# A change to a kernel

A Trainium2 kernel in raw Bass. Each change is traced through the code before it is run; then its result is given, and at the end why.

## The inputs

From the reference program:

~~~python
kernel_name = 'mk_vit_tower_d1_tok_img1024_r4_5d6909'
~~~

The reference program's inputs, by name, type and shape:

~~~text
x: float32 [16, 3, 96, 96]
L0_tok_W: float32 [768, 256]
L0_tok_b: float32 [256]
L0_tok_class_token: float32 [1, 1, 256]
L0_tok_pos_emb: float32 [1, 37, 256]
L0_attn_w_qkv: float32 [256, 768]
L0_attn_w_o: float32 [256, 256]
L0_ffn_w_queries: float32 [256, 256]
L0_ffn_keys: float32 [4, 128, 2, 32]
L0_ffn_down_embed: float32 [4096, 256]
L0_ffn_up_embed: float32 [4096, 256]
L0_ffn_w_gate: float32 [512, 256]
L0_ffn_w_up: float32 [512, 256]
L0_ffn_w_down: float32 [256, 512]
~~~

## The kernel

This version passes the check below. Parts that the changes do not touch are left out, as marked.

~~~python
import concourse.bass as bass
from concourse import mybir
from contextlib import ExitStack
F32 = mybir.dt.float32
F16 = mybir.dt.float16
F32R = mybir.dt.float32r
BF16 = mybir.dt.bfloat16
U32 = mybir.dt.uint32
ALU = mybir.AluOpType
ACT = mybir.ActivationFunctionType
AX = mybir.AxisListType
B, CIN, IMG, PATCH = 16, 3, 96, 16
SIDE = IMG // PATCH
D = 256
S = SIDE * SIDE + 1
T = B * S
KC_TOK = CIN * PATCH * PATCH // 128
DC = D // 128
H, DK = 16, 16
HP = 128 // DK
PER = 111 // S
GROUPS = [(b, min(PER, B - b)) for b in range(0, B, PER)]
ROWS = PER * S
FULL = B // PER
LEFT = B - FULL * PER
PAIRS = H // 2
FH, NK, FN, TOPK = 4, 128, 32, 8
SLOTS = FH * TOPK
E = 4096
EX = E // NK
INTER = 512
IC = INTER // 128
Q = 4
TT = 32
TILES = -(-T // 128)
TP = TILES * 128
BANK = 512
HALF = T // 2
ACT_HEADS = (1, 3, 5)
POOL_HEADS = (0, 2, 4)
SEGS = [4, 4, 6, 6, 12]
ROUND = 8
RING = 4
EPS = 1e-5
WSCALE = float(2 ** 14)
NEG = -1e30
C_ID = 0
C_COS = C_ID + 128
C_SIN = C_COS + S
C_CAUSAL = C_SIN + S
C_HEAD = C_CAUSAL + S
C_PAR = C_HEAD + HP
C_IOTA = C_PAR + 2 * DK
C_ALL = C_IOTA + 128
def valid(j):
    return min(TT, (T - j * 128) // Q)
def vit_tower(nc, x, w_tok, b_tok, cls_tok, pos, w_qkv, w_o, w_queries, keys, down_e, up_e,
              w_gate, w_up, w_down, consts, out):
    ctx = ExitStack()
    with ctx:
        def sb(name, shape, dt=F32):
            return ctx.enter_context(nc.sbuf_tensor(name, shape, dt))
        def sem(name):
            return ctx.enter_context(nc.semaphore(name))
        con = sb("con", [128, C_ALL])
        ident = con[:, C_ID:C_ID + 128]
        ident_h = sb("ident_h", [128, 128], BF16)
        ident_r = sb("ident_r", [128, 128], F32R)
        causal_h = sb("causal_h", [128, S], BF16)
        slot_a_words = RING * 2 * Q * EX * ROUND // 2
        w_words = DC * D + 2 * FH * NK + 2 * DC * INTER + 2 * TP
        late = sb("late", [128, max(slot_a_words, w_words)])
        A = late[:, 0:slot_a_words].bitcast(F16).rearrange("p (i a q x t) -> p i a q x t", i=RING, a=2, q=Q, x=EX)
        w_at = [0]
        def late_part(*dims):
            width = dims[0] * dims[1]
            w_at[0] += width
            return late[:, w_at[0] - width:w_at[0]].rearrange("p (a b) -> p a b", a=dims[0])
        wqT = late_part(DC, D)
        keysBD = late_part(2, FH * NK).rearrange("p a (h k) -> p a h k", h=FH)
        gateT = late_part(DC, INTER)
        upT = late_part(DC, INTER)
        qT = late_part(2, TP)
        downT = sb("downT", [128, IC, D])
        ue = sb("ue", [128, EX, D])
        rows = sb("rows", [128, TILES * D])
        hnT = rows[:, 0:DC * T].rearrange("p (k t) -> p k t", k=DC)
        resid = rows[:, :].rearrange("p (j d) -> p j d", j=TILES)
        actT = sb("actT", [128, IC, T])
        de = sb("de", [128, 2, 2, D])
        de_hi = sb("de_hi", [128, 2, 2, D], F32R)
        de_lo = sb("de_lo", [128, 2, 2, D], F32R)
        deT = sb("deT", [128, 3, 2, DC, 128], F32R)
        hn_hi = sb("hn_hi", [128, DC, T], F32R)
        hn_lo = sb("hn_lo", [128, DC, T], F32R)
        big = sb("big", [128, EX * T])
        sil = big[:, :].rearrange("p (e t) -> p e t", e=EX)
        at = 0
        def part(width):
            nonlocal at
            at += width
            assert at <= EX * T
            return big[:, at - width:at]
        tok_words = CIN * PATCH * IMG + KC_TOK * (T + D)
        early = part(tok_words)
        x_sb = early[:, 0:CIN * PATCH * IMG].rearrange("p (c r w) -> p c r w", c=CIN, r=PATCH)
        patchT = early[:, CIN * PATCH * IMG:tok_words - KC_TOK * D].rearrange("p (k t) -> p k t", k=KC_TOK)
        wtok = early[:, tok_words - KC_TOK * D:tok_words].rearrange("p (k n) -> p k n", k=KC_TOK)
        kexp = early[:, 0:2 * B * HP * S].rearrange("p (a b h s) -> p a b h s", a=2, b=B, h=HP)
        slot_words = max(14 * D, RING * ROUND * 128 // 2)
        slots = sb("slots", [128, slot_words])
        slots_h = slots[:, :].bitcast(F16)
        R = slots_h[:, 0:RING * ROUND * 128].rearrange("p (i y t) -> p i y t", i=RING, y=128)
        nat = slots[:, 0:14 * D].rearrange("p (a n) -> p a n", n=D)
        wq_nat, gate_nat, up_nat = nat[:, 0:2, :], nat[:, 2:6, :], nat[:, 6:10, :]
        down_nat = slots[:, 10 * D:14 * D].rearrange("p (a n) -> p a n", a=2)
        vT = slots[:, DC * T:3 * DC * T].rearrange("p (k b two s) -> p k b two s", k=DC, b=B, two=2)
        ue_flat = ue[:, :, :].rearrange("p e n -> p (e n)")
        qpad = ue_flat[:, 0:2 * PER * (FULL * ROWS + S)].rearrange("p (a x) -> p a x", a=2)
        vblk = ue_flat[:, 2 * PER * (FULL * ROWS + S):2 * PER * (FULL * ROWS + S) + B * D].rearrange("p (b c) -> p b c", b=B)
        x_re = ue_flat[:, 2 * PER * (FULL * ROWS + S):2 * PER * (FULL * ROWS + S) + CIN * PATCH * IMG].rearrange(
            "p (c w n) -> p c w n", c=CIN, w=SIDE)
        xnT = actT[:, :, :].rearrange("p c t -> p (c t)")[:, 0:DC * T].rearrange("p (k t) -> p k t", k=DC)
        wqkv = part(DC * 3 * D).rearrange("p (k n) -> p k n", k=DC)
        q_left = part(2 * LEFT * S).rearrange("p (a s) -> p a s", a=2)
        wo = part(DC * D).rearrange("p (k n) -> p k n", k=DC)
        posful = part(D)
        addend = part(D)
        h = part(len(GROUPS) * D).rearrange("p (g n) -> p g n", n=D)
        keys_nat = part(FH * 2 * FN).rearrange("p (a h n) -> p a h n", h=FH, a=2)
        pr = part(2 * H * S).rearrange("p (g h s) -> p g h s", g=2, h=H)
        pT = part(2 * PAIRS * ROWS).rearrange("p (g c r) -> p g c r", g=2, c=PAIRS)
        rot_at = at - 2 * H * S - 2 * PAIRS * ROWS
        rot = big[:, rot_at:rot_at + 4 * T].rearrange("p (i t) -> p i t", i=4)
        oT = part(2 * 2 * ROWS).rearrange("p (g a r) -> p g a r", g=2, a=2)
        xn = sb("xn", [128, 2, D])
        stats = sb("stats", [128, 6])
        mv = sb("mv", [128, 2])
        rs = sb("rs", [128, 1])
        veps, nhalf = sb("veps", [128, 1]), sb("nhalf", [128, 1])
        red = sb("red", [128, 3, H])
        top = sb("top", [128, 2, FH, TOPK])
        topi = sb("topi", [128, 2, FH, TOPK], U32)
        topf = sb("topf", [128, 2, FH, TOPK])
        cand = sb("cand", [128, FH, TOPK, TOPK])
        best = sb("best", [128, FH, TOPK])
        besti = sb("besti", [128, FH, TOPK], U32)
        sel = sb("sel", [128, 2, FH, TOPK], U32)
        self_ = sb("self_", [128, 2, FH, TOPK])
        pick = sb("pick", [128, 2, FH, TOPK])
        oneh = sb("oneh", [128, FH, TOPK, TOPK])
        iota_rep = sb("iota_rep", [128, 128, ROUND], F16)
        over = sb("over", [128, FH, TOPK])
        ex = sb("ex", [128, TILES, FH, TOPK])
        den = sb("den", [128, TILES, FH])
        pack = sb("pack", [128, TILES, 4, SLOTS], F16)
        packT = sb("packT", [128, TILES, 4, TT], F16)
        eqx = sb("eqx", [128, 2, EX, ROUND], F16)
        fin = xn
        sg = slots[:, 0:T]
        kT = slots[:, 0:DC * T].rearrange("p (a t) -> p a t", a=DC)
        ps = ctx.enter_context(nc.psum_tensor("ps", [128, 8, 512], F32))
        def flat(bank, width):
            return ps[:, bank:bank + 2, :].rearrange("p a c -> p (a c)")[:, 0:width]
        def halves(tile):
            return tile.rearrange("p (a t) -> p a t", a=2)
        h_dram = nc.dram_tensor("h_scratch", (T, D), F32, kind="Internal").ap()
        ld_con, ld_wtok, ld_pos, ld_bias = sem("ld_con"), sem("ld_wtok"), sem("ld_pos"), sem("ld_bias")
        ld_x = [sem(f"ld_x{c}") for c in range(CIN)]
        ld_qkv, ld_wo, ld_nat, ld_ue = sem("ld_qkv"), sem("ld_wo"), sem("ld_nat"), sem("ld_ue")
        ld_de = [sem("ld_de0"), sem("ld_de1")]
        ld_res, st_h = sem("ld_res"), sem("st_h")
        st_out = [sem("st_out0"), sem("st_out1")]
        var_ready, rstd_ready = sem("var_ready"), sem("rstd_ready")
        dve_chain, act_chain, pool_chain = sem("dve_chain"), sem("act_chain"), sem("pool_chain")
        s_const, s_zero = sem("s_const"), sem("s_zero")
        ld_gated, pe_gated, act_gated = sem("ld_gated"), sem("pe_gated"), sem("act_gated")
        pe_nat, act_nat, re_dve, re_act = sem("pe_nat"), sem("act_nat"), sem("re_dve"), sem("re_act")
        pe_patch, patch_dve, patch_act = sem("pe_patch"), sem("patch_dve"), sem("patch_act")
        pe_emb, xn_ready, pe_xn, xnT_ready = sem("pe_emb"), sem("xn_ready"), sem("pe_xn"), sem("xnT_ready")
        kexp_pool, q_ready, pe_qk, rope_done, kT_ready, kexp_dve, kexp_act = (
            sem("kexp_pool"), sem("q_ready"), sem("pe_qk"), sem("rope_done"), sem("kT_ready"), sem("kexp_dve"), sem("kexp_act"))
        pe_vT, vT_ready, pe_v, v_dve, v_act = sem("pe_vT"), sem("vT_ready"), sem("pe_v"), sem("v_dve"), sem("v_act")
        pe_sc, sc_sub, exp_done, prob_ready = sem("pe_sc"), sem("sc_sub"), sem("exp_done"), sem("prob_ready")
        pe_pT, pT_ready, pe_o, oT_ready, pe_wo = (
            sem("pe_pT"), sem("pT_ready"), sem("pe_o"), sem("oT_ready"), sem("pe_wo"))
        hn_ready, pe_hn, hnT_ready, hn_lo_ready, h_ready = (
            sem("hn_ready"), sem("pe_hn"), sem("hnT_ready"), sem("hn_lo_ready"), sem("h_ready"))
# ... lines 189 to 191 left out
        split_ready = sem("split_ready")
        pe_deT, deT_ready, pe_s, sil_ready = sem("pe_deT"), sem("deT_ready"), sem("pe_s"), sem("sil_ready")
        lg_ready, lg_exp, slots_ready = sem("lg_ready"), sem("lg_exp"), sem("slots_ready")
        eqx_ready, a_pool = sem("eqx_ready"), sem("a_pool")
        pe_p, g_ready, pe_out, fin_ready = sem("pe_p"), sem("g_ready"), sem("pe_out"), sem("fin_ready")
        rounds = [(j, t0, min(ROUND, valid(j) - t0)) for j in range(TILES) for t0 in range(0, valid(j), ROUND)]
        POOL_Q = 2
        NG = len(GROUPS)
        def weigh(engine, i, q):
            j, t0, w = rounds[i]
            own = slice(SLOTS * q, SLOTS * (q + 1))
            return engine.tensor_tensor(
                A[own, i % RING, :, q, :, 0:w],
                eqx[own, i % 2, :, 0:w].unsqueeze(1).broadcast_to([SLOTS, 2, EX, w]),
                packT[own, j, 2:4, t0:t0 + w].unsqueeze(2).broadcast_to([SLOTS, 2, EX, w]), ALU.mult)
        NG_BANKS = 6
        def load_experts(queue, e2):
            queue.dma_start(de[:, e2 % 2, :, :],
                            down_e[e2 * 256:(e2 + 1) * 256, :].rearrange("(a p) n -> p a n", p=128)
                            ).then_inc(ld_de[e2 % 2], 16)
        def load_pixels(queue, c):
            queue.dma_start(x_sb[0:SIDE * B, c].rearrange("p a w -> p (a w)"),
                            x[:, c, :, :].rearrange("b (r a) w -> r b (a w)", r=SIDE)).then_inc(ld_x[c], 16)
        block = ctx.enter_context(nc.Block())
        @block.sync
        def _(sp):
# ... lines 218 to 249 left out
            sp.wait_ge(st_h, 16 * NG)
            sp.wait_ge(pe_s, EX)
            for j in range(TILES):
                r = Q * valid(j)
                sp.dma_start(resid[0:r, j, :], h_dram[j * 128:j * 128 + r, :]).then_inc(ld_res, 16)
            for j in range(TILES):
                r = Q * valid(j)
                sp.wait_ge(fin_ready, j + 1)
                sp.dma_start(out[j * 128:j * 128 + r, :], fin[0:r, j % 2, :]).then_inc(st_out[j % 2], 16)
            for i in range(2):
                sp.wait_ge(st_out[i], 16 * len(range(i, TILES, 2)))
        @block.gpsimd
        def _(pool):
# ... lines 263 to 265 left out
            nc.gpsimd.memset(keysBD[:, :, :, :], 0.0).then_inc(s_zero, 1)
            nc.gpsimd.memset(qT[:, :, (TILES - 1) * 128:TP], 0.0).then_inc(s_zero, 1)
            def rstd(i, gi):
                r = GROUPS[gi][1] * S
                pool.wait_ge(var_ready, i + 1)
                nc.gpsimd.tensor_scalar(veps[0:r, :], mv[0:r, 1:2], EPS, None, ALU.add).then_inc(pool_chain, 1)
                pool.wait_ge(pool_chain, i + 2)
                nc.gpsimd.tensor_tensor(rs[0:r, :], veps[0:r, :], nhalf[0:r, :], ALU.pow).then_inc(rstd_ready, 1)
# ... lines 274 to 281 left out
            for i in range(EX // 2):
# ... lines 283 to 285 left out
                if i >= EX // 2 - 2:
                    pool.wait_ge(pe_sim, 2 * TILES)
                    pool.wait_ge(pe_gu, IC)
                    w = slot_a_words // 2
# ... lines 290 to 303 left out
        def _(act):
# ... lines 305 to 307 left out
            act.wait_ge(ld_con, 16)
            nc.scalar.copy(ident_h[:, :], ident).then_inc(s_const, 1)
            nc.scalar.copy(ident_r[:, :], ident).then_inc(s_const, 1)
            nc.scalar.copy(causal_h[:, :], con[:, C_CAUSAL:C_CAUSAL + S]).then_inc(s_const, 1)
            act.wait_ge(ld_x[CIN - 1], 16)
            for w in range(SIDE):
                nc.scalar.copy(x_re[0:SIDE * B, CIN - 1, w, :].rearrange("p (r n) -> p r n", r=PATCH),
                               x_sb[0:SIDE * B, CIN - 1, :, w * PATCH:(w + 1) * PATCH]).then_inc(re_act, 1)
            act.wait_ge(s_zero, 1)
            for u in range(1, 2 * KC_TOK, 2):
# ... lines 318 to 320 left out
                dst = dst.rearrange("p b (r c) -> p c r b", c=SIDE)[:, 3 * half:3 * half + 3]
                nc.scalar.copy(dst, ps[:, u % 4, 0:3 * SIDE * B].rearrange("p (c r b) -> p c r b", c=3, b=B)
                               ).then_inc(patch_act, 1)
            nc.scalar.copy(iota_rep[:, :, :], con[:, C_IOTA:C_IOTA + 128].unsqueeze(2).broadcast_to([128, 128, ROUND])
                           ).then_inc(s_const, 1)
            def xn_copy(gi):
                b0, n = GROUPS[gi]
                act.wait_ge(pe_xn, gi + 1)
                r = n * S
                nc.scalar.copy(xnT[:, :, b0 * S:b0 * S + r],
                               ps[:, 6 + gi % 2, 0:2 * r].rearrange("p (k t) -> p k t", k=2)).then_inc(xnT_ready, 1)
            for gi in range(NG - 2):
                xn_copy(gi)
            act.wait_ge(pe_nat, 1)
            nc.scalar.copy(wqT[:, :, :].rearrange("p k (a b) -> p (k a) b", a=2),
                           ps[:, 4, :].rearrange("p (a b) -> p a b", a=4)).then_inc(act_nat, 1)
            xn_copy(NG - 2)
            act.wait_ge(pe_nat, 2)
            act.wait_ge(s_zero, 3)
            for hh in range(FH):
                nc.scalar.copy(keysBD[32 * hh:32 * hh + 32, :, hh, :],
                               ps[32 * hh:32 * hh + 32, 5, 0:256].rearrange("p (a b) -> p a b", a=2)
                               ).then_inc(act_nat, 1)
            xn_copy(NG - 1)
            def gated_copy(u):
                act.wait_ge(pe_gated, u + 1)
                src = ps[:, u % 2, :].rearrange("p (a b) -> p a b", a=4)
                if u < 4:
                    dst = (gateT, upT)[u // 2][:, u % 2, :].rearrange("p (a b) -> p a b", a=4)
                else:
                    dst = downT[:, 2 * (u - 4):2 * (u - 4) + 2, :].rearrange("p k (a b) -> p (k a) b", a=2)
                nc.scalar.copy(dst, src).then_inc(act_gated, 1)
            def spread(a):
                act.wait_ge(kT_ready, 2 * (a + 1))
                for hh in ACT_HEADS:
                    nc.scalar.mul(kexp[:, a, :, hh, :], kT[:, a, :].rearrange("p (b s) -> p b s", s=S),
                                  con[:, C_HEAD + hh:C_HEAD + hh + 1]).then_inc(kexp_act, 1)
            spread(0)
            for c in range(DC):
                act.wait_ge(pe_vT, c + 1)
                src = ps[:, 2 * c:2 * c + 2, 0:HALF].rearrange("p a (b s) -> p a b s", s=S)
                for i in range(2):
                    nc.scalar.copy(vT[:, c, :, i, :].rearrange("p (a b) s -> p a b s", a=2), src
                                   ).then_inc(vT_ready, 1)
            spread(1)
            def values(u):
                act.wait_ge(pe_v, u + 1)
                for e in range(2):
                    nc.scalar.mul(
                        vblk[0:2 * S, 2 * u:2 * u + 2, :].rearrange("p b (c e d) -> p (b c) e d", e=2, d=DK)[:, :, e],
                        ps[0:2 * S, 2 + u % 6, :].rearrange("p (c e d) -> p c e d", e=2, d=DK)[:, :, e],
                        con[0:2 * S, C_PAR + e * DK:C_PAR + e * DK + 1]).then_inc(v_act, 1)
            def exponentials(gi):
                r = GROUPS[gi][1] * S
                act.wait_ge(sc_sub, gi + 1)
                nc.scalar.activation(pr[0:r, gi % 2], pr[0:r, gi % 2], ACT.Exp,
                                     scale=DK ** -0.5).then_inc(exp_done, 1)
            def hn_copy(gi):
                b0, n = GROUPS[gi]
                r = n * S
                act.wait_ge(pe_hn, gi + 1)
                for dst in (hnT, hn_hi):
                    nc.scalar.copy(dst[:, :, b0 * S:b0 * S + r],
                                   ps[:, 7, 0:2 * r].rearrange("p (k t) -> p k t", k=2)).then_inc(hnT_ready, 1)
            values(1)
            values(3)
            exponentials(0)
            values(5)
            values(7)
            exponentials(1)
            for gi, (b0, n) in enumerate(GROUPS):
                r = n * S
                act.wait_ge(pe_pT, gi + 1)
                if gi >= 2:
                    act.wait_ge(pe_o, gi - 1)
                nc.scalar.copy(pT[0:2 * S, gi % 2, :, 0:r].rearrange("p (a c) r -> p a c r", a=2),
                               ps[0:2 * S, 2:4, 0:4 * r].rearrange("p a (c r) -> p a c r", c=4)
                               ).then_inc(pT_ready, 1)
                if gi >= NG - 2:
                    gated_copy(3 * (gi - NG + 2))
                act.wait_ge(pe_o, gi + 1)
                if gi >= 2:
                    act.wait_ge(pe_wo, gi - 1)
                nc.scalar.copy(oT[:, gi % 2, :, 0:r],
                               ps[:, 4, 0:256].rearrange("p (a r) -> p a r", a=2)[:, :, 0:r]).then_inc(oT_ready, 1)
                if gi >= NG - 2:
                    gated_copy(3 * (gi - NG + 2) + 1)
                if gi >= 1:
                    hn_copy(gi - 1)
                if gi >= NG - 2:
                    gated_copy(3 * (gi - NG + 2) + 2)
                if gi + 2 < NG:
                    exponentials(gi + 2)
            def deT_copy(e):
                act.wait_ge(pe_deT, e + 1)
                if e >= 3:
                    act.wait_ge(pe_s, e - 2)
                nc.scalar.copy(deT[:, e % 3], ps[:, e % 2, :].bitcast(F32R)
                               .rearrange("p (i k y) -> p i k y", i=2, k=DC)).then_inc(deT_ready, 1)
            deT_copy(0)
            deT_copy(1)
            hn_copy(NG - 1)
            act.wait_ge(s_zero, 4)
            for p in range(2):
                act.wait_ge(pe_q, p + 1)
                nc.scalar.copy(qT[:, p, 0:BANK], ps[:, 2 + 2 * p, :]).then_inc(qT_ready, 1)
                nc.scalar.copy(qT[:, p, BANK:TP].rearrange("p (q t) -> p q t", q=Q)[:, :, 0:valid(TILES - 1)],
                               ps[:, 3 + 2 * p, 0:T - BANK].rearrange("p (q t) -> p q t", q=Q)).then_inc(qT_ready, 1)
            e = 0
            act.wait_ge(st_h, 16 * NG)
            for j, seg in enumerate(SEGS):
                for i in range(seg):
                    if j == TILES - 1 and i == 5:
                        act.wait_ge(lg_ready, TILES)
                        nc.scalar.activation(ex[:, :, :, :], ex[:, :, :, :], ACT.Exp).then_inc(lg_exp, 1)
                    if e + 2 < EX:
                        deT_copy(e + 2)
                    act.wait_ge(pe_s, e + 1)
                    nc.scalar.activation(halves(sil[:, e, :]), ps[:, 2 + 2 * (e % 2):4 + 2 * (e % 2), 0:HALF], ACT.Silu).then_inc(sil_ready, 1)
                    e += 1
                if j < IC:
                    act.wait_ge(pe_gate, j + 1)
                    if j >= 1:
                        act.wait_ge(gu_done, j)
                    nc.scalar.activation(halves(sg), ps[:, 2:4, 0:HALF], ACT.Silu).then_inc(gate_act, 1)
        @block.vector
        def _(dve):
            counts, newest = {}, []
            def chain(ins, then=dve_chain):
                counts[then] = counts.get(then, 0) + 1
                ins.then_inc(then, 1)
                newest[:] = [(then, counts[then])]
            def behind():
                dve.wait_ge(*newest[0])
            norms = [0]
            def norm(rows, src, dst, then):
                norms[0] += 1
                behind()
                chain(nc.vector.bn_stats(stats[0:rows, :], src))
                behind()
                chain(nc.vector.bn_aggr(mv[0:rows, :], stats[0:rows, :]), var_ready)
                dve.wait_ge(rstd_ready, norms[0])
                behind()
                chain(nc.vector.tensor_scalar(dst, src, mv[0:rows, 0:1], rs[0:rows, :],
                                              ALU.subtract, ALU.mult), then)
            for c in range(CIN - 1):
                dve.wait_ge(ld_x[c], 16)
                for w in range(SIDE):
                    chain(nc.vector.tensor_copy(x_re[0:SIDE * B, c, w, :].rearrange("p (r n) -> p r n", r=PATCH),
                                                x_sb[0:SIDE * B, c, :, w * PATCH:(w + 1) * PATCH]), re_dve)
            dve.wait_ge(s_zero, 1)
            for u in range(0, 2 * KC_TOK, 2):
                dve.wait_ge(pe_patch, u + 1)
                kc = u // 2
                dst = patchT[:, kc, :].rearrange("p (b s) -> p b s", s=S)[:, :, 1:]
                dst = dst.rearrange("p b (r c) -> p c r b", c=SIDE)[:, 0:3]
                chain(nc.vector.tensor_copy(dst, ps[:, u % 4, 0:3 * SIDE * B]
                                            .rearrange("p (c r b) -> p c r b", c=3, b=B)), patch_dve)
            dve.wait_ge(ld_pos, 16 * 2)
            chain(nc.vector.tensor_tensor(posful[0:ROWS, :], posful[0:ROWS, :], addend[0:ROWS, :], ALU.add))
            for gi, (b0, n) in enumerate(GROUPS):
                r = n * S
                dve.wait_ge(pe_emb, gi + 1)
                behind()
                chain(nc.vector.tensor_tensor(h[0:r, gi, :], ps[0:r, (4 + gi) % NG_BANKS, 0:D], posful[0:r, :], ALU.add))
                if gi >= 2:
                    dve.wait_ge(pe_xn, gi - 1)
                norm(r, h[0:r, gi, :], xn[0:r, gi % 2, :], xn_ready)
            cosb = con[:, C_COS:C_COS + S].unsqueeze(1).unsqueeze(1).broadcast_to([128, 2, B // 2, S])
            sinb = con[:, C_SIN:C_SIN + S].unsqueeze(1).unsqueeze(1).broadcast_to([128, 2, B // 2, S])
            def rotate(t):
                dve.wait_ge(pe_qk, t + 1)
                for i, (odd, table) in enumerate(((0, cosb), (1, sinb), (0, sinb), (1, cosb))):
                    src = ps[:, 4 * t + odd:4 * t + 4:2, 0:HALF].rearrange("p a (b s) -> p a b s", s=S)
                    behind()
                    chain(nc.vector.tensor_tensor(rot[:, i, :].rearrange("p (a b s) -> p a b s", a=2, s=S),
                                                  src, table, ALU.mult), rope_done if i == 3 else dve_chain)
                behind()
            def pieces(a):
                heads = slice(64 * a, 64 * a + 64)
                return ((heads, slice(0, 64), 0, ALU.subtract), (heads, slice(64, 128), 2, ALU.add))
            rotate(0)
            for a in range(2):
                for src, dst, i, op in pieces(a):
                    chain(nc.vector.tensor_tensor(kT[dst, a, :], rot[src, i, :], rot[src, i + 1, :], op), kT_ready)
            rotate(1)
            dve.wait_ge(s_zero, 2)
            for a in range(2):
                window = qpad[:, a, :].rearrange("p (i x) -> p i x", i=PER)[:, :, 0:FULL * ROWS]
                window = window.rearrange("p i (g r) -> p i g r", g=FULL)[:, :, :, 0:S]
                for src, dst, i, op in pieces(a):
                    v = [rot[src, i + n, 0:FULL * ROWS].rearrange("p (g i s) -> p i g s", i=PER, s=S)
                         for n in range(2)]
                    chain(nc.vector.tensor_tensor(window[dst], v[0], v[1], op), q_ready)
                    chain(nc.vector.tensor_tensor(q_left[dst, a, :], rot[src, i, FULL * ROWS:T],
                                                  rot[src, i + 1, FULL * ROWS:T], op), q_ready)
            behind()
            for a in range(2):
                for hh in range(HP):
                    if hh in ACT_HEADS + POOL_HEADS:
                        continue
                    chain(nc.vector.tensor_scalar(kexp[:, a, :, hh, :], kT[:, a, :].rearrange("p (b s) -> p b s", s=S),
                                                  con[:, C_HEAD + hh:C_HEAD + hh + 1], None, ALU.mult), kexp_dve)
            par = con[0:2 * S, C_PAR:C_PAR + 2 * DK].unsqueeze(1).broadcast_to([2 * S, 2 * PAIRS, 2 * DK])
            def values(u):
                dve.wait_ge(pe_v, u + 1)
                chain(nc.vector.tensor_tensor(
                    vblk[0:2 * S, 2 * u:2 * u + 2, :].rearrange("p b (c d) -> p (b c) d", d=2 * DK),
                    ps[0:2 * S, 2 + u % 6, :].rearrange("p (c d) -> p c d", d=2 * DK), par, ALU.mult), v_dve)
            def softmax_front(gi):
                r = GROUPS[gi][1] * S
                dve.wait_ge(pe_sc, gi + 1)
                if gi >= 2:
                    dve.wait_ge(pe_pT, gi - 1)
                sc = ps[0:r, 0:2, 0:HALF].rearrange("p a (h s) -> p a h s", s=S)
                behind()
                chain(nc.vector.tensor_reduce(red[0:r, 0, :].rearrange("p (a h) -> p a h", a=2), sc, AX.X, ALU.max))
                behind()
                chain(nc.vector.tensor_tensor(pr[0:r, gi % 2].rearrange("p (a h) s -> p a h s", a=2), sc,
                                              red[0:r, 0, :].rearrange("p (a h) -> p a h", a=2).unsqueeze(3)
                                              .broadcast_to([r, 2, HP, S]), ALU.subtract), sc_sub)
            def softmax_back(gi):
                r = GROUPS[gi][1] * S
                dve.wait_ge(exp_done, gi + 1)
                behind()
                chain(nc.vector.tensor_reduce(red[0:r, 1, :], pr[0:r, gi % 2], AX.X, ALU.add))
                behind()
                chain(nc.vector.reciprocal(red[0:r, 2, :], red[0:r, 1, :]))
                behind()
                chain(nc.vector.tensor_tensor(pr[0:r, gi % 2], pr[0:r, gi % 2],
                                              red[0:r, 2, :].unsqueeze(2).broadcast_to([r, H, S]), ALU.mult),
                      prob_ready)
            def hidden(gi):
                r = GROUPS[gi][1] * S
                dve.wait_ge(pe_wo, gi + 1)
                behind()
                chain(nc.vector.tensor_tensor(h[0:r, gi, :], ps[0:r, 5 + gi % 2, 0:D], h[0:r, gi, :], ALU.add), h_ready)
                if gi >= 2:
                    dve.wait_ge(pe_hn, gi - 1)
                norm(r, h[0:r, gi, :], xn[0:r, gi % 2, :], hn_ready)
# ... lines 561 to 579 left out
            def build_slots(i):
# ... lines 581 to 596 left out
                for q in range(Q if i < RING else Q - POOL_Q):
                    chain(weigh(nc.vector, i, q), slots_ready)
            for j in range(TILES):
                for p in range(2):
                    dve.wait_ge(pe_sim, 2 * j + p + 1)
# ... lines 602 to 647 left out
                if j < IC:
                    dve.wait_ge(gate_act, j + 1)
                    dve.wait_ge(pe_gu, j + 1)
                    chain(nc.vector.scalar_tensor_tensor(halves(actT[:, j, :]), halves(sg), WSCALE,
                                                         ps[:, 4:6, 0:HALF], ALU.mult, ALU.mult), gu_done)
            dve.wait_ge(lg_exp, 1)
            exf = ex[:, :, :, :].rearrange("p j h k -> p (j h) k")
# ... lines 655 to 659 left out
            chain(nc.vector.scalar_tensor_tensor(exf, exf, WSCALE,
                                                 denf.unsqueeze(2).broadcast_to([128, TILES * FH, TOPK]),
                                                 ALU.mult, ALU.mult))
            behind()
# ... lines 664 to 674 left out
            def finish(j):
                v = valid(j)
                dve.wait_ge(pe_out, j + 1)
                if j == 0:
                    dve.wait_ge(ld_res, 16 * TILES)
                if j >= 2:
                    dve.wait_ge(st_out[j % 2], 16 * (j // 2))
                chain(nc.vector.scalar_tensor_tensor(fin[0:Q * v, j % 2, :], ps[0:Q * v, 4 + j % 2, 0:D],
                                                     1.0 / WSCALE, resid[0:Q * v, j, :], ALU.mult, ALU.add),
                      fin_ready)
            for i, (j, t0, w) in enumerate(rounds):
# ... lines 686 to 694 left out
                elif RING <= i < len(rounds) - RING:
                    build_slots(i + RING)
                if t0 + w == valid(j) and j >= 1:
                    finish(j - 1)
            finish(TILES - 1)
        @block.tensor
        def _(pe):
            mm, tr = nc.tensor.matmul, nc.tensor.transpose
            pe.wait_ge(ld_con, 16)
            for u in range(2 * KC_TOK):
                kc, half = divmod(u, 2)
                c, px = kc // 2, slice(128 * (kc % 2), 128 * (kc % 2) + 128)
                if kc % 2 == 0 and half == 0:
                    if c < CIN - 1:
                        pe.wait_ge(re_dve, SIDE * (c + 1))
# ... lines 710 to 720 left out
            def rows_T(gi, ready, bank, done):
                r = GROUPS[gi][1] * S
                pe.wait_ge(ready, gi + 1)
                for k in range(DC):
                    last = tr(ps[:, bank, k * r:(k + 1) * r], xn[0:r, gi % 2, k * 128:(k + 1) * 128],
                              ident[0:r, 0:r])
                last.then_inc(done, 1)
            for gi, (b0, n) in enumerate(GROUPS):
                r = n * S
                for k in range(KC_TOK):
                    last = mm(ps[0:r, (4 + gi) % NG_BANKS, 0:D], patchT[:, k, b0 * S:b0 * S + r], wtok[:, k, :],
                              start=(k == 0), stop=(k == KC_TOK - 1))
                last.then_inc(pe_emb, 1)
# ... lines 734 to 746 left out
            def rope_input(t, a, odd):
                base = (D, 0)[t]
                for k in range(DC):
                    last = mm(ps[:, 4 * t + 2 * a + odd, 0:HALF], wqkv[:, k, base + odd:base + D:2],
                              xnT[:, k, a * HALF:(a + 1) * HALF], start=(k == 0), stop=(k == DC - 1))
                return last
            pe.wait_ge(ld_qkv, 16)
# ... lines 754 to 767 left out
            for c in range(DC):
                for a in range(2):
                    for k in range(DC):
                        last = mm(ps[:, 2 * c + a, 0:HALF], wqkv[:, k, 2 * D + c * 128:2 * D + (c + 1) * 128],
                                  xnT[:, k, a * HALF:(a + 1) * HALF], start=(k == 0), stop=(k == DC - 1))
                last.then_inc(pe_vT, 1)
            def values(u):
                for i in range(2):
                    b = 2 * u + i
                    for c in range(DC):
                        last = tr(ps[0:2 * S, 2 + u % 6, i * D + c * 128:i * D + (c + 1) * 128],
                                  vT[:, c, b, :, :].rearrange("p two s -> p (two s)"), ident)
                last.then_inc(pe_v, 1)
            def scores(gi, a):
                b0, n = GROUPS[gi]
                r = n * S
                if gi >= 1 and a == 0:
                    pe.wait_ge(sc_sub, gi)
                bank = a
                mm(ps[0:r, bank, 0:HALF], ident_h[0:r, 0:r],
                   causal_h[0:r, :].unsqueeze(1).broadcast_to([r, HP, S]), start=True, stop=False)
                for i in range(n):
                    w0 = (i * FULL + gi) * ROWS
                    last = mm(ps[0:r, bank, 0:HALF], qpad[:, a, w0:w0 + r] if gi < FULL else q_left[:, a, :],
                              kexp[:, a, b0 + i].rearrange("p h s -> p (h s)"), start=False, stop=(i == n - 1))
                if a == 1:
                    last.then_inc(pe_sc, 1)
            def probs_T(gi):
                r = GROUPS[gi][1] * S
                pe.wait_ge(prob_ready, gi + 1)
                if gi >= 1:
                    pe.wait_ge(pT_ready, gi)
                for c in range(PAIRS):
                    last = tr(ps[0:2 * S, 2 + c // 4, (c % 4) * r:(c % 4 + 1) * r],
                              pr[0:r, gi % 2, 2 * c:2 * c + 2, :].rearrange("p h s -> p (h s)"), ident[0:r, 0:r])
                last.then_inc(pe_pT, 1)
            def attend(gi):
# ... lines 805 to 808 left out
                for i in range(n):
                    for c in range(PAIRS):
                        p0 = 32 * (c % 4)
                        col = 128 * (c // 4) + i * S
                        last = mm(ps[p0:p0 + 32, 4, col:col + S],
                                  vblk[0:2 * S, b0 + i, 32 * c:32 * c + 32],
                                  pT[0:2 * S, gi % 2, c, i * S:(i + 1) * S], start=True, stop=True,
                                  tile_position=(0, p0))
                last.then_inc(pe_o, 1)
            def project(gi):
                r = GROUPS[gi][1] * S
                pe.wait_ge(oT_ready, gi + 1)
                if gi >= 2:
                    pe.wait_ge(h_ready, gi - 1)
                for k in range(DC):
                    last = mm(ps[0:r, 5 + gi % 2, 0:D], oT[:, gi % 2, k, 0:r], wo[:, k, :], start=(k == 0),
                              stop=(k == DC - 1))
                last.then_inc(pe_wo, 1)
# ... lines 827 to 833 left out
            pe.wait_ge(kexp_act, 2 * len(ACT_HEADS))
            pe.wait_ge(s_const, 4)
            scores(0, 0)
            scores(0, 1)
            pe.wait_ge(v_dve, 1)
            values(6)
            pe.wait_ge(v_act, 2)
            values(7)
            scores(1, 0)
            scores(1, 1)
            pe.wait_ge(v_dve, B // 4)
            pe.wait_ge(v_act, B // 2)
            pe.wait_ge(ld_wo, 16)
            def gated_T(u):
                if u == 0:
                    pe.wait_ge(ld_gated, 16 * 3)
                    pe.wait_ge(sc_sub, NG)
                if u >= 2:
                    pe.wait_ge(act_gated, u - 1)
                if u < 4:
                    k = u % 2
                    blocks = [(gate_nat, up_nat)[u // 2][:, a, k * 128:(k + 1) * 128] for a in range(4)]
                else:
                    blocks = [down_nat[:, a, k * 128:(k + 1) * 128] for k in (2 * u - 8, 2 * u - 7) for a in range(2)]
                for i, src in enumerate(blocks):
                    last = tr(ps[:, u % 2, i * 128:(i + 1) * 128], src, ident)
                last.then_inc(pe_gated, 1)
            for gi in range(NG):
                spare = 3 * (gi - NG + 2)
                probs_T(gi)
                if gi + 2 < NG:
                    scores(gi + 2, 0)
                else:
                    gated_T(spare)
                attend(gi)
                if gi + 2 < NG:
                    scores(gi + 2, 1)
                else:
                    gated_T(spare + 1)
                project(gi)
                if gi >= 1:
                    if gi >= 2:
                        pe.wait_ge(hnT_ready, 2 * (gi - 1))
                    rows_T(gi - 1, hn_ready, 7, pe_hn)
                if gi + 2 >= NG:
                    gated_T(spare + 2)
            def de_T(e):
                i = (e // 2) % 2
                if e % 2 == 0:
                    pe.wait_ge(split_ready, 2 * (e // 2 + 1))
                if e >= 2:
                    pe.wait_ge(deT_ready, e - 1)
                for n, src in enumerate((de_hi, de_lo)):
                    for k in range(DC):
                        last = tr(ps[:, e % 2, (2 * n + k) * 128:(2 * n + k + 1) * 128].bitcast(F32R),
                                  src[:, i, e % 2, k * 128:(k + 1) * 128], ident_r[:, :])
                last.then_inc(pe_deT, 1)
            pe.wait_ge(act_gated, 6)
            de_T(0)
            de_T(1)
            pe.wait_ge(hnT_ready, 2 * (NG - 1))
            rows_T(NG - 1, hn_ready, 7, pe_hn)
            pe.wait_ge(hnT_ready, 2 * NG)
            for p in range(2):
                for a in range(2):
                    for k in range(DC):
                        cols = (slice(0, BANK), slice(BANK, T))[a]
                        last = mm(ps[:, 2 + 2 * p + a, 0:cols.stop - cols.start], wqT[:, k, p * 128:(p + 1) * 128],
                                  hnT[:, k, cols],
                                  start=(k == 0), stop=(k == DC - 1))
                last.then_inc(pe_q, 1)
            def sims(j, p):
                if j >= 1:
                    pe.wait_ge(sim_read, 2 * (j - 1) + p + 1)
                mm(ps[:, 6 + p, :], qT[:, p, j * 128:(j + 1) * 128],
                   keysBD[:, p, :, :].rearrange("p h k -> p (h k)"), start=True, stop=True).then_inc(pe_sim, 1)
            pe.wait_ge(qT_ready, 4)
            def gated(bank, w, c, done):
                for a in range(2):
                    for k in range(DC):
                        last = mm(ps[:, bank + a, 0:HALF], w[:, k, c * 128:(c + 1) * 128],
                                  hnT[:, k, a * HALF:(a + 1) * HALF], start=(k == 0), stop=(k == DC - 1))
                last.then_inc(done, 1)
            pe.wait_ge(hn_lo_ready, 2)
            e = 0
            for j, seg in enumerate(SEGS):
                for _ in range(seg):
                    if e + 2 < EX:
                        de_T(e + 2)
                    pe.wait_ge(deT_ready, e + 1)
                    if e >= 2:
                        pe.wait_ge(sil_ready, e - 1)
                    for a in range(2):
                        parts = [(i, src, k) for k in range(DC) for i, src in ((0, hn_hi), (0, hn_lo), (1, hn_hi))]
                        for n, (i, src, k) in enumerate(parts):
                            last = mm(ps[:, 2 + 2 * (e % 2) + a, 0:HALF], deT[:, e % 3, i, k, :],
                                      src[:, k, a * HALF:(a + 1) * HALF], start=(n == 0), stop=(n == len(parts) - 1))
                    last.then_inc(pe_s, 1)
                    if e == 0:
                        sims(0, 0)
                        sims(0, 1)
                    e += 1
                if j < IC:
                    pe.wait_ge(sil_ready, e - 1)
                    gated(2, gateT, j, pe_gate)
                    pe.wait_ge(sil_ready, e)
                    gated(4, upT, j, pe_gu)
                if j + 1 < TILES:
                    sims(j + 1, 0)
                    sims(j + 1, 1)
                if j < IC:
                    pe.wait_ge(gate_act, j + 1)
                    pe.wait_ge(gu_done, j + 1)
            n_p = 0
            def experts(j, lo, hi, n_g):
                v = valid(j)
                acc = ps[0:Q * v, 4 + j % 2, 0:D]
                if lo == 0:
                    if j == 0:
                        pe.wait_ge(sil_ready, EX)
                        pe.wait_ge(ld_ue, 16 * 4)
                    if j >= 2:
                        pe.wait_ge(fin_ready, j - 1)
                    for c in range(IC):
                        mm(acc, actT[:, c, j * 128:j * 128 + Q * v], downT[:, c, :], start=(c == 0), stop=False)
                    pe.wait_ge(g_ready, n_g)
                for e in range(lo, hi):
                    last = mm(acc, sil[:, e, j * 128:j * 128 + Q * v], ue[:, e, :], start=False, stop=(e == EX - 1))
                if hi == EX:
                    last.then_inc(pe_out, 1)
            for j in range(TILES):
                n_g, done = n_p, 0
                n_r = -(-valid(j) // ROUND)
                for i in range(n_r):
                    if j >= 1:
                        hi = EX * (i + 1) // n_r
                        experts(j - 1, done, hi, n_g)
                        done = hi
                    w = min(ROUND, valid(j) - i * ROUND)
                    pe.wait_ge(slots_ready, Q * (n_p + 1) if n_p < RING
                               else Q * RING + (Q - POOL_Q) * (n_p - RING + 1))
                    if n_p >= RING:
                        pe.wait_ge(a_pool, POOL_Q * (n_p - RING + 1))
                    if n_p == 1:
                        pe.wait_ge(sil_ready, EX - 1)
                    if n_p >= 2:
                        pe.wait_ge(g_ready, n_p - 1)
                    for t in range(w):
                        dense = flat(2 * (n_p % 2), 2 * BANK)[:, Q * EX * t:Q * EX * (t + 1)]
                        for a in range(2):
                            last = mm(dense, R[:, n_p % RING, :, t],
                                      A[:, n_p % RING, a, :, :, t].rearrange("p q x -> p (q x)"),
                                      start=(a == 0), stop=(a == 1))
                    last.then_inc(pe_p, 1)
                    n_p += 1
            experts(TILES - 1, 0, EX, n_p)
def constants():
    import numpy as np
    c = np.zeros((128, C_ALL), np.float32)
    c[:, C_ID:C_ID + 128] = np.eye(128)
    half = DK // 2
    freq = (1.0 / np.float32(10000.0) ** (np.arange(half, dtype=np.float32) / half)).astype(np.float32)
    ang = (np.arange(S, dtype=np.float32)[None, :] * freq[:, None]).astype(np.float32)
    pair = np.arange(128) % half
    c[:, C_COS:C_COS + S] = np.cos(ang)[pair]
    c[:, C_SIN:C_SIN + S] = np.sin(ang)[pair]
    row = np.arange(128) % S
    c[:, C_CAUSAL:C_CAUSAL + S] = np.where(np.arange(S)[None, :] <= row[:, None], 0.0, NEG)
    c[:, C_HEAD:C_HEAD + HP] = np.arange(HP)[None, :] == (np.arange(128) % 64 // half)[:, None]
    c[:, C_PAR:C_PAR + 2 * DK] = (np.arange(2 * DK) // DK)[None, :] == (np.arange(128) // S)[:, None]
    c[:, C_IOTA:C_IOTA + 128] = np.arange(128)[None, :]
    return c
_INS = ["x", "L0_tok_W", "L0_tok_b", "L0_tok_class_token", "L0_tok_pos_emb", "L0_attn_w_qkv", "L0_attn_w_o",
        "L0_ffn_w_queries", "L0_ffn_keys", "L0_ffn_down_embed", "L0_ffn_up_embed", "L0_ffn_w_gate",
        "L0_ffn_w_up", "L0_ffn_w_down"]
def kernel(**inputs):
    import numpy as _np
    import concourse.bacc as _bacc
    from concourse.bass_utils import run_bass_kernel_spmd as _run
    nc = _bacc.Bacc("TRN2", target_bir_lowering=False, num_devices=1)
    arrays, args = {}, []
    for name in _INS:
        a = _np.ascontiguousarray(inputs[name])
        arrays[f"in_{name}"] = a
        args.append(nc.dram_tensor(f"in_{name}", a.shape, mybir.dt.from_np(a.dtype), kind="ExternalInput").ap())
    c = constants()
    arrays["in_consts"] = c
    args.append(nc.dram_tensor("in_consts", c.shape, F32, kind="ExternalInput").ap())
    out = nc.dram_tensor("out_0", (T, D), F32, kind="ExternalOutput").ap()
    vit_tower(nc, *args, out)
    r = _run(nc, [arrays], core_ids=[0])
    return r.results[0]["out_0"].reshape(B, S, D)
~~~

## The check

Each version is built for the chip and then run in the instruction-level simulator with its race detector on. The run must end, and the outputs must be finite and agree with the reference within bounds. A version can fail by a data race, a semaphore race, a deadlock, NaN or inf, wrong values, a read of memory that it has not written, or a refusal by the build. The simulator fills memory that was never written with NaN and refuses most reads of bytes that still belong to an earlier tile.

## Change 1, to the kernel above

~~~diff
--- before.py
+++ after.py
@@ -38,7 +38,7 @@
 HALF = T // 2
 ACT_HEADS = (1, 3, 5)
 POOL_HEADS = (0, 2, 4)
-SEGS = [4, 4, 6, 6, 12]
+SEGS = [4, 4, 5, 5, 14]
 ROUND = 8
 RING = 4
 EPS = 1e-5
@@ -430,7 +430,7 @@
             act.wait_ge(st_h, 16 * NG)
             for j, seg in enumerate(SEGS):
                 for i in range(seg):
-                    if j == TILES - 1 and i == 5:
+                    if j == TILES - 1 and i == 7:
                         act.wait_ge(lg_ready, TILES)
                         nc.scalar.activation(ex[:, :, :, :], ex[:, :, :, :], ACT.Exp).then_inc(lg_exp, 1)
                     if e + 2 < EX:
~~~

### Trace

1. Hunks, in order.
 - `SEGS` goes from [4, 4, 6, 6, 12] to [4, 4, 5, 5, 14]. It sets the segment lengths of the expert loops on the tensor and scalar queues, and so where `gated`, `sims` and the gate Silu fall. It touches PSUM banks 2 to 7 and semaphores `sil_ready`, `pe_s`, `pe_gate`, `pe_gu`, `pe_sim`, `gate_act`, `gu_done`.
 - The softmax `ACT.Exp` on `ex` moves from i == 5 to i == 7 of the last segment. It touches `lg_ready`, `lg_exp`.

2. Totals. EX = 4096/128 = 32. Old sum is 32, new sum is 4+4+5+5+14 = 32. The tensor and scalar loops both enumerate the same list, so `pe_s` and `sil_ready` still end at 32. TILES = ceil(592/128) = 5, matching five segments.

3. The Exp position. Segment 4 formerly began at e = 20, so i = 5 meant e = 25. Now it begins at e = 18, so i = 7 means e = 25 again. Can the scalar queue hang in `act.wait_ge(lg_ready, TILES)`? The last similarities, `sims(4, 0)` and `sims(4, 1)`, are issued after segment 3, now at e = 18, before expert 18. At e = 25 the scalar queue has delivered `sil_ready` 25, so the tensor queue is well past them. The vector lines that raise `lg_ready` are partly left out. On the printed lines, no new cycle appears.

4. Pool queue. For i >= 14 it waits `pe_sim` >= 10 and `pe_gu` >= 4. Both are reached right after segment 3, at e = 18. `de_T(28)`, the first that needs split pair 14, is issued at e = 26. The waits are met earlier than before, so this closes.

5. PSUM banks of the experts. Expert e writes `ps[:, 2 + 2 * (e % 2) + a, 0:HALF]`: even e uses banks 2 and 3, odd e uses banks 4 and 5. The reuse wait `if e >= 2: pe.wait_ge(sil_ready, e - 1)` covers Silu of expert e-2, the same parity. That rule does not depend on segments.

6. The gate and up projections at a segment's end. The code reads `pe.wait_ge(sil_ready, e - 1)`, `gated(2, gateT, j, pe_gate)`, `pe.wait_ge(sil_ready, e)`, `gated(4, upT, j, pe_gu)`, where e is the count already issued. Is the bank that each call takes free?
 - j = 0, e = 4: `sil_ready` >= 3 covers experts 0 to 2. Banks 2 and 3 last held expert 2, which is read. Then `sil_ready` >= 4 covers expert 3 in banks 4 and 5. Closed.
 - j = 1, e = 8: expert 6 is covered by 7, expert 7 by 8. Closed.
 - j = 2, e = 13: the last expert is 12, even, in banks 2 and 3. `sil_ready` >= 12 covers only experts 0 to 11. Expert 12 would need 13.
 - j = 3, e = 18: expert 16 is covered by 17, expert 17 by 18. Closed.

7. Following j = 2. The tensor queue issues expert 12 into banks 2 and 3 and raises `pe_s` to 13. The scalar queue waits `act.wait_ge(pe_s, e + 1)`, here 13, then reads `ps[:, 2:4, 0:HALF]` with Silu into `sil[:, 12, :]`. The tensor queue needs only `sil_ready` 12, raised by expert 11, before `gated(2, gateT, 2, pe_gate)` writes banks 2 and 3 with `start=(k == 0)`.

8. Does another wait stand between? After expert 12's matmuls, the printed tensor stream has only that `sil_ready` wait before `gated`. Its `de_T(14)` and `deT_ready` waits come before those matmuls, and the scalar queue issues its copy for 14 before Silu 12. The wait for 13 stands after the gate matmuls and protects only the second call. So the write and Silu 12 are unordered.

9. Consequence. The Trainium skill's PSUM page says two engines in the same bank and quadrant collide without arbitration, and colliding reads return wrong data. Even without overlap in time, Silu 12 may read gate sums. The other direction is closed: the gate Silu follows Silu 12 in the scalar queue's program and waits `pe_gate`.

10. Forecast. The Exp move and pool waits look sound, and no deadlock follows. The odd count 13 breaks the parity that the `e - 1` wait relies on. The missing order holds on every schedule, so the race detector should report banks 2 and 3 before any value comparison.

Verdict before the run: it fails with a data race (chance of passing: 3 in 100).

### Result

The version failed with a data race.

~~~text
PsumBankConflict: PSUM bank conflict (core 0): Activation READ(ps) and the earlier PE WRITE(ps) both use PSUM bank 2, partitions 0-31, and nothing orders them: the earlier instruction is PE instruction #661 and engine Activation is only synchronized with PE instructions through #660.
Prior Instruction I-2296 :  PE Matmult wait:S[sil_ready]>=12 out=[dt.float32@ps_set+1024:[[4096, 128], [1, 296]]] in=[dt.float32@rows_set:[[1280, 128], [1, 296]], dt.float32@late_set+1792:[[4864, 128], [1, 128]]] start_tensor_calc=True stop_tensor_calc=False tile_size=(128, 128) tile_position=(0, 0) 
Current Instruction I-555 : ACT Activation wait:S[pe_s]>=13 out=[dt.float32@big_set+7104:[[18944, 128], [1, 592]]] in=[dt.float32@ps_set+1024:[[4096, 128], [512, 2], [1, 296]], 0, 1, 0] func=ActivationFunctionType.Silu  update:S[sil_ready]++1
~~~

## Trying a fix

Step 7 found it: the PE write waiting `sil_ready` >= 12 is `gated(2, gateT, 2, pe_gate)`, and the Activation Silu waiting `pe_s` >= 13 reads expert 12 from bank 2. The 13 experts follow from segment length 5; the gate wait must count the last Silu when e is odd.

~~~diff
--- before.py
+++ after.py
@@ -935,5 +935,5 @@
                     e += 1
                 if j < IC:
-                    pe.wait_ge(sil_ready, e - 1)
+                    pe.wait_ge(sil_ready, e - 1 + e % 2)
                     gated(2, gateT, j, pe_gate)
                     pe.wait_ge(sil_ready, e)
~~~

The gate waits become 3, 7, 13 and 17, so the last reader of banks 2 and 3 is counted at every segment end; the up wait already counts all experts. Silu 12 needs only `pe_s` 13 and the copy for expert 14, both issued before the new wait, so no cycle appears. The segment total stays 32. The remaining risk is an ordering in the left-out vector or pool lines that the earlier segment ends disturb; it looks small. Chance of passing: 93 in 100.

The patched version passed the check.

The run confirms that the patch cures the fault while all of the change stays; the patched version was not run on a chip. Only the wait of j = 2 rises, from 12 to 13; the other three keep their values. The up wait for 13 is then already met. The pass also bears out the forecast that the left-out lines are not disturbed. The printed code shows no other place to mend.

## Why change 1 failed

The rule comes from the code: expert e alternates between two bank pairs by parity, while the gate projection always takes banks 2 and 3. A wait on the count minus one leaves out the last expert issued, so it is enough only when that expert is odd, that is, when the cumulative count is even. Before the change the counts 4, 8, 14 and 20 were all even, and only for that reason was the wait enough to protect the gate write.

A chip could give wrong results (not run): the Trainium skill's PSUM page says such accesses are not arbitrated and colliding reads mostly return wrong data. A late read would also take gate sums.

The trace in hindsight. The forecast was right. Step 6 decided it by running every segment end, and steps 7 and 8 gave the exact pair in the message. Step 3 rested partly on left-out vector lines for `lg_ready`, and step 4 on partly left-out pool lines. The first run stopped at the conflict and left those doubts open. The patched version keeps the new `SEGS` and the moved Exp and passes, so in the simulator neither place hangs or races. No second fault showed.

To carry over. When segment lengths change in a loop that alternates PSUM banks by parity, recompute the running count at each segment end and check that a wait on count minus one still covers the last reader of the bank taken next.
